# A change to a kernel

A Trainium2 kernel in raw Bass. Each change is traced through the code before it is run; then its result is given, and at the end why.

## The inputs

From the reference program:

~~~python
kernel_name = 'mk_xattn_ffn_d4_seqx_r8_e48c22'
~~~

The reference program's inputs, by name, type and shape:

~~~text
x: float32 [128, 64, 128]
ctx_1024: float32 [128, 64, 128]
mask_Bx1xSxS2_ff0: float32 [128, 1, 64, 64]
mask_SxS2_bk1: bool [64, 64]
L0_xattn_w_q: float32 [128, 128]
L0_xattn_w_k: float32 [128, 128]
L0_xattn_w_v: float32 [128, 128]
L0_xattn_w_o: float32 [128, 128]
L0_ffn_W: float32 [128, 128]
L0_ffn_Wp: float32 [32, 128]
L0_ffn_bp: float32 [32]
L0_ffn_sim: float32 [32, 4]
L0_ffn_temp: float32 [1]
L0_ffn_Wd0: float32 [1, 128]
L0_ffn_Wu0: float32 [128, 1]
L0_ffn_Wd1: float32 [2, 128]
L0_ffn_Wu1: float32 [128, 2]
L0_ffn_Wd2: float32 [4, 128]
L0_ffn_Wu2: float32 [128, 4]
L0_ffn_Wd3: float32 [8, 128]
L0_ffn_Wu3: float32 [128, 8]
L1_xattn_Wq: float32 [128, 128]
L1_xattn_Wk: float32 [128, 128]
L1_xattn_Wv: float32 [128, 128]
L1_xattn_bv: float32 [128]
L1_xattn_Wo: float32 [128, 128]
L1_xattn_bo: float32 [128]
L1_ffn_gate_w: float32 [16, 128]
L1_ffn_w1: float32 [16, 128, 64]
L1_ffn_w3: float32 [16, 128, 64]
L1_ffn_w2: float32 [16, 64, 128]
L2_xattn_wo_w: float32 [128, 128]
L2_xattn_wo_b: float32 [128]
L2_ffn_W_r: float32 [128, 128]
L2_ffn_W_k: float32 [128, 128]
L2_ffn_W_v: float32 [128, 128]
L2_ffn_mu_r: float32 [128]
L2_ffn_mu_k: float32 [128]
L3_xattn_Wq: float32 [128, 128]
L3_xattn_bq: float32 [128]
L3_xattn_Wk: float32 [128, 128]
L3_xattn_bk: float32 [128]
L3_xattn_Wv: float32 [128, 128]
L3_xattn_bv: float32 [128]
L3_xattn_Wo: float32 [128, 128]
L3_xattn_bo: float32 [128]
L3_ffn_wqkv: float32 [2, 128, 1536]
L3_ffn_q_scale: float32 [2, 64]
L3_ffn_k_scale: float32 [2, 64]
L3_ffn_wo: float32 [2, 512, 128]
L3_ffn_ln_g: float32 [2, 128]
L3_ffn_ln_b: float32 [2, 128]
L3_ffn_w1: float32 [2, 128, 682]
L3_ffn_b1: float32 [2, 682]
L3_ffn_w2: float32 [2, 341, 128]
L3_ffn_b2: float32 [2, 128]
~~~

## The kernel

This version passes the check below. Parts that the changes do not touch are left out, as marked.

~~~python
from contextlib import ExitStack
import numpy as np
import concourse.bass as bass
from concourse import mybir
F32 = mybir.dt.float32
ACT = mybir.ActivationFunctionType
ALU = mybir.AluOpType
AX = mybir.AxisListType.X
P = 128
S = 64
NSEQ = 128
TILES = NSEQ * S // P
GT = 4
GROUPS = TILES // GT
GTOK = GT * P
GSEQ = GTOK // S
# ... lines 17 to 28 left out
LHEADS, LD, LPAIRS = 8, 64, 4
# ... lines 30 to 46 left out
        self.sem, self.base, self.per, self.ahead = sem, 0, 0, 0
    def opens(self, per, ahead=0):
        self.per, self.ahead = per, ahead
# ... lines 50 to 52 left out
    def at(self, g, k):
        return g * self.per + (self.base + k)
def build_program(nc, w, x_in, ctx_t, mask_l2, mask_l3, out):
    with ExitStack() as ctx:
        def sb(name, shape, dt=F32):
            return ctx.enter_context(nc.sbuf_tensor(name, shape, dt))
        signals = {}
        def signal(name, per=0, ahead=0):
            if name not in signals:
                assert per == 0 or name in GROUP_SIGNALS, name
                signals[name] = Signal(ctx.enter_context(nc.semaphore(name)))
            signals[name].opens(per, ahead)
            return signals[name]
# ... lines 66 to 77 left out
        row_bias = {n: sb("b_" + n, [P, P]) for n in ("L1_o", "L2_o", "L3_o")}
        col_bias = {n: sb("b_" + n, [P, 1]) for n in ("L1_v", "L3_v", "L3_q", "L3_k")}
# ... lines 80 to 83 left out
        ci = [sb(f"ci{i}", [P, GSEQ, 2, S]) for i in range(2)]
        kblk = [sb(f"kblk{i}", [P, HEADS, GTOK]) for i in range(2)]
        q_t = [sb(f"q_t{i}", [P, GTOK]) for i in range(2)]
# ... lines 87 to 103 left out
        wide = [t[:, :, :].rearrange("p a b -> p (a b)")[:, i * GTOK:(i + 1) * GTOK]
# ... lines 105 to 120 left out
        w_mix = {n: sb("w_mix_" + n, [P, P]) for n in "rkv"}
        mu = {n: sb("mu_" + n, [P, 1]) for n in "rk"}
        one_less_mu = {n: sb("one_less_mu_" + n, [P, 1]) for n in "rk"}
# ... lines 124 to 143 left out
        ps_scores = [ctx.enter_context(nc.psum_tensor(f"ps_s{i}", [P, 2, 512], F32)) for i in range(2)]
        ps_pt = ctx.enter_context(nc.psum_tensor("ps_pt", [P, 2, 512], F32))
        ps_o = ctx.enter_context(nc.psum_tensor("ps_o", [P, 512], F32))
        ps_pj = ctx.enter_context(nc.psum_tensor("ps_pj", [P, 512], F32))
# ... lines 148 to 179 left out
        with nc.Block() as block:
            @block.sync
            def _(sp):
                for dst, src in loads:
                    sp.dma_start(dst, src).then_inc(loaded.sem, 16)
                sp.wait_ge(zeroed.sem, len(row_bias) + 3 + DEPTH)
                for dst, src in late_loads:
                    sp.dma_start(dst, src).then_inc(loaded_late.sem, 16)
# ... lines 188 to 207 left out
            def _(pool):
                zero_keys_and_values(pool, 1)
                pool.wait_ge(blanked[1].sem, 4)
                for n in GROUP_SIGNALS:
                    pool.sem_inc(signals[n].sem, 1)
# ... lines 213 to 244 left out
        pool_turn = signal("pool_turn")
# ... lines 246 to 252 left out
        xt_in_psum = signal("xt_in_psum")
        xt_ready = signal("xt_ready")
        added = signal("added")
# ... lines 256 to 266 left out
        def norm_stats(dve, g, shifted=None):
            for u in range(GT):
                rows = tile_of(g, u) if shifted is None else shifted[:, u, :]
                dve.bn_stats(bn[:, u, :], rows).then_inc(bn_done.sem, 1)
            dve.wait_ge(bn_done.sem, bn_done.at(g, GT))
            dve.tensor_tensor(mean[:, :], bn[:, :, 1], bn[:, :, 4], ALU.add).then_inc(bn_done.sem, 1)
            dve.tensor_tensor(mean_gap[:, :], bn[:, :, 1], bn[:, :, 4], ALU.subtract)\
               .then_inc(bn_done.sem, 1)
            dve.tensor_tensor(dev[:, :], bn[:, :, 2], bn[:, :, 5], ALU.add).then_inc(bn_done.sem, 1)
            dve.wait_ge(bn_done.sem, bn_done.at(g, GT + 3))
            dve.tensor_scalar(mean[:, :], mean[:, :], 0.5, None, ALU.mult).then_inc(bn_done.sem, 1)
            dve.tensor_tensor(mean_gap[:, :], mean_gap[:, :], mean_gap[:, :], ALU.mult)\
               .then_inc(bn_done.sem, 1)
            dve.tensor_scalar(dev[:, :], dev[:, :], 1.0 / P, LN_EPS, ALU.mult, ALU.add)\
               .then_inc(bn_done.sem, 1)
            dve.wait_ge(bn_done.sem, bn_done.at(g, GT + 6))
            dve.scalar_tensor_tensor(out=var_eps[:, :], in0=mean_gap[:, :], scalar=0.25,
                                     in1=dev[:, :], op0=ALU.mult, op1=ALU.add)\
               .then_inc(var_ready.sem, 1)
        def normalise(dve, g, shifted=None):
            dve.wait_ge(r0_ready.sem, r0_ready.at(g, 1))
            dve.tensor_tensor(r_sq[:, :], r0[:, :], r0[:, :], ALU.mult).then_inc(newton.sem, 1)
            dve.wait_ge(newton.sem, newton.at(g, 1))
            dve.tensor_tensor(r_sq[:, :], r_sq[:, :], var_eps[:, :], ALU.mult).then_inc(newton.sem, 1)
            dve.wait_ge(newton.sem, newton.at(g, 2))
            dve.tensor_scalar(r_sq[:, :], r_sq[:, :], -0.5, 1.5, ALU.mult, ALU.add)\
               .then_inc(newton.sem, 1)
            dve.wait_ge(newton.sem, newton.at(g, 3))
            dve.tensor_tensor(rstd[:, :], r0[:, :], r_sq[:, :], ALU.mult).then_inc(newton.sem, 1)
            dve.wait_ge(newton.sem, newton.at(g, 4))
            dve.wait_ge(xt_in_psum.sem, xt_in_psum.at(g, 0))
            for u in range(GT):
                rows = tile_of(g, u) if shifted is None else shifted[:, u, :]
                dve.tensor_scalar(x_norm[:, u, :], rows, mean[:, u:u + 1],
                                  rstd[:, u:u + 1], ALU.subtract, ALU.mult)\
                   .then_inc(x_norm_ready.sem, 1)
# ... lines 303 to 308 left out
        def root(pool, g):
            pool.wait_ge(var_ready.sem, var_ready.at(g, 1))
            pool.wait_ge(newton.sem, newton.at(g, 0))
            pool.tensor_tensor(r0[:, :], var_eps[:, :], minus_half[:, 0:GT], ALU.pow).then_inc(r0_ready.sem, 1)
        def transpose_x(pe, g):
            pe.wait_ge(x_norm_ready.sem, x_norm_ready.at(g, GT))
            for u in range(GT):
                last = pe.transpose(ps_pj[:, u * P:(u + 1) * P], x_norm[:, u, :], ident[:, :])
            last.then_inc(xt_in_psum.sem, 1)
        def run_groups_2(eng, body):
            with eng.Fori(0, GROUPS // 2 - 1) as pair:
                body(pair * 2, 0, True, True)
                body(pair * 2 + 1, 1, True, True)
            body(GROUPS - 2, 0, True, False)
            body(GROUPS - 1, 1, False, False)
        def cross_attention(name, scale, mask=None, mask_per_seq=None, project=True, relu=False):
# ... lines 325 to 357 left out
            with nc.Block() as block:
                @block.sync
                def _(sp):
                    def load(g, par, first):
                        if not first:
                            sp.wait_ge(v_in_psum.sem, v_in_psum.at(g - 1, 1))
                            sp.sem_inc(sp_turn.sem, 1)
                        src = ctx_t[:, bass.ds(g * GTOK, GTOK)].rearrange("p (b k) -> p b k", k=S)
                        for j in range(2):
                            sp.dma_start(ci[par][:, :, j, :], src).then_inc(c_loaded.sem, 16)
                    def load_mask(g, par, first):
                        if mask_per_seq is None:
                            return
                        if not first:
                            sp.wait_ge(mask_added.sem, mask_added.at(g - 1, 1))
                            sp.sem_inc(sp_turn.sem, 1)
                        sp.dma_start(mask2[par][:, :, :], mask_per_seq[:, bass.ds(g * GT, GT), :])\
                          .then_inc(m_loaded.sem, 16)
                    def place_keys(g, par, first):
# ... lines 377 to 380 left out
                        sp.sem_inc(sp_turn.sem, 1)
                        if not first:
                            sp.wait_ge(scored.sem, scored.at(g - 1, 1))
                            sp.sem_inc(sp_turn.sem, 1)
                        src = k_t[:, :] if project else ci[par][:, :, 0, :]
                        for h in range(HEADS):
                            rows = slice(h * HD, (h + 1) * HD)
                            dst = kblk[par][rows, h, :]
                            if not project:
                                dst = dst.rearrange("p (b k) -> p b k", k=S)
                            sp.dma_start(dst, src[rows]).then_inc(k_placed.sem, 16)
                    def body(g, par, ahead, ahead2):
                        if ahead2:
                            load(g + 2, par, False)
                            load_mask(g + 2, par, False)
                            place_keys(g + 2, par, False)
# ... lines 397 to 404 left out
                def _(pool):
                    if bv is None:
                        return
                    def body(g, par, ahead, ahead2):
                        pool.wait_ge(x_norm_ready.sem, x_norm_ready.at(g, GT))
                        pool.sem_inc(pool_turn.sem, 1)
                        rows = x[:, bass.ds(g * GT, GT), :]
                        pool.tensor_tensor(rows, rows, out_bias[name][:, :].unsqueeze(1).broadcast_to([P, GT, P]),
                                           ALU.add).then_inc(bias_added.sem, 1)
# ... lines 414 to 416 left out
                def _(dve):
# ... lines 418 to 454 left out
                    def add_residual(g, u):
                        if u == 0 and bv is not None:
                            dve.wait_ge(bias_added.sem, bias_added.at(g, 1))
                            dve.sem_inc(dve_turn.sem, 1)
# ... lines 459 to 463 left out
                        if relu:
                            dve.scalar_tensor_tensor(out=rows, in0=projected, scalar=0.0, in1=rows, op0=ALU.max,
                                                     op1=ALU.add).then_inc(added.sem, 1)
                        else:
                            dve.tensor_tensor(rows, projected, rows, ALU.add).then_inc(added.sem, 1)
# ... lines 469 to 503 left out
                def _(act):
                    act.preload_act_table_set(LN_EXP)
                    def keys(g):
# ... lines 507 to 510 left out
                        if bk is None:
                            act.activation(k_t[:, :], ps_pj[:, :], ACT.Copy).then_inc(kt_ready.sem, 1)
# ... lines 513 to 522 left out
                    def x_transposed(g, par, first):
                        act.wait_ge(xt_in_psum.sem, xt_in_psum.at(g, 1))
                        if project:
                            act.wait_ge(q_in_psum.sem, q_in_psum.at(g, 0))
                            act.activation(x_norm_t[:, :], ps_pj[:, :], ACT.Copy).then_inc(xt_ready.sem, 1)
                        else:
                            if not first:
                                act.wait_ge(scored.sem, scored.at(g - 1, 0))
                            act.activation(q_t[par][:, :], ps_pj[:, :], ACT.Copy).then_inc(xt_ready.sem, 1)
                    def queries(g, par, first):
# ... lines 533 to 537 left out
                        if bq is None:
                            act.activation(q_t[par][:, :], ps_pj[:, :], ACT.Copy).then_inc(qt_ready.sem, 1)
# ... lines 540 to 546 left out
                    def copy_turned(g, u):
                        act.wait_ge(turned.sem, turned.at(g, 2 + u + 1))
                        act.wait_ge(summed.sem, summed.at(g, u))
                        act.activation(probs_t[:, :, :], ps_pt[:, :, :].rearrange("p a (r t) -> p (a r) t", t=P),
                                       ACT.Copy).then_inc(pt_ready.sem, 1)
                    def o_transposed(g, u):
                        act.wait_ge(ot_in_psum.sem, ot_in_psum.at(g, u + 1))
                        act.activation(o_t[:, :], ps_pt[:, 0, 0:P], ACT.Copy).then_inc(ot_ready.sem, 1)
# ... lines 555 to 587 left out
                    if bv is not None:
                        act.wait_ge(bias_made.sem, 2)
                        act.activation(out_bias[name][:, :], projected, ACT.Copy).then_inc(bias_made.sem, 1)
# ... lines 591 to 593 left out
                def _(pe):
                    pe.sem_inc(turned.sem, 2)
# ... lines 596 to 607 left out
                    def project_q(g):
                        if not project:
                            return
                        pe.wait_ge(xt_ready.sem, xt_ready.at(g, 1))
                        pe.matmul(ps_pj[:, :], wq[:, :], x_norm_t[:, :], start=True, stop=True)\
                          .then_inc(q_in_psum.sem, 1)
                    def project_v(g, par, c):
# ... lines 615 to 620 left out
                        for b in range(4):
                            twice = ci[par][:, 4 * c + b, :, :].rearrange("p j k -> p (j k)")
                            dst = ps_pj[:, b * P:(b + 1) * P]
# ... lines 624 to 644 left out
                    def turn_probs(g, u):
                        pe.wait_ge(exp_ready.sem, exp_ready.at(g, u + 1))
                        flat = probs[u % 2][:, :, :].rearrange("p h k -> p (h k)")
# ... lines 648 to 656 left out
                    def weigh_values(g, u, par):
# ... lines 658 to 662 left out
                        pe.wait_ge(added.sem, added.at(g, max(u - 1, 0)))
# ... lines 664 to 676 left out
                    def body(g, par, ahead, ahead2):
# ... lines 678 to 706 left out
                        pe.wait_ge(added.sem, added.at(g, GT - 1))
# ... lines 708 to 724 left out
        def run_groups(eng, body):
            with eng.Fori(0, GROUPS - 2, 2) as g:
                body(g, 0, True)
                body(g + 1, 1, True)
            body(GROUPS - 2, 0, True)
            body(GROUPS - 1, 1, False)
        class Steps:
            def __init__(self, eng, sig, g, k=0):
                self.eng, self.sig, self.g, self.k = eng, sig, g, k
            def __call__(self, ins):
                self.k += 1
                ins.then_inc(self.sig.sem, 1)
                self.eng.wait_ge(self.sig.sem, self.sig.at(self.g, self.k))
        def copy_x_transposed(act, g, par, used, used_value):
            act.wait_ge(xt_in_psum.sem, xt_in_psum.at(g, 1))
            if used is not None:
                act.wait_ge(used.sem, used_value)
            act.activation(q_t[par][:, :], ps_pj[:, :], ACT.Copy).then_inc(xt_ready.sem, 1)
# ... lines 743 to 790 left out
        def low_rank_experts():
# ... lines 792 to 802 left out
            with nc.Block() as block:
                @block.tensor
                def _(pe):
                    def turn_and_route(g, par, first=False):
                        if not first:
                            pe.wait_ge(xt_ready.sem, xt_ready.at(g - 1, 1))
                        transpose_x(pe, g)
                        pe.wait_ge(xt_ready.sem, xt_ready.at(g, 1))
# ... lines 811 to 817 left out
                    def base(g, par):
                        pe.wait_ge(added.sem, added.at(g, 0))
# ... lines 820 to 833 left out
                    def body(g, par, ahead, ahead2):
                        base(g, par)
                        up(g)
                        if ahead2:
                            turn_and_route(g + 2, par)
# ... lines 839 to 842 left out
                def _(act):
# ... lines 844 to 853 left out
                    def body(g, par, ahead, ahead2):
                        act.wait_ge(gates_in_psum.sem, gates_in_psum.at(g, 1))
                        act.wait_ge(y_done.sem, y_done.at(g, 0))
                        act.activation(gates_t[:, :], ps_pt[:, 1, :], ACT.Copy).then_inc(gates_t_ready.sem, 1)
                        if ahead:
                            route_exps(g + 1)
                        if ahead2:
                            copy_x_transposed(act, g + 2, par, y_done, y_done.at(g, 1))
# ... lines 862 to 871 left out
                def _(dve):
                    def col(t, i):
                        return small[t][:, :, i]
                    def choose(g, more):
# ... lines 876 to 925 left out
                        while step.k < 25:
                            step.k += 1
                            dve.sem_inc(chain.sem, 1)
                    def body(g, par, ahead, ahead2):
                        if ahead:
                            choose(g + 1, ahead2)
                        dve.wait_ge(y_done.sem, y_done.at(g, 1))
                        flat = window_of(g)
                        dve.tensor_tensor(flat, ps_o[:, :], flat, ALU.add).then_inc(added.sem, 1)
# ... lines 935 to 939 left out
        def mixture():
# ... lines 941 to 962 left out
            with nc.Block() as block:
                @block.tensor
                def _(pe):
                    pe.sem_inc(mixed.sem, SLOTS)
                    def router(g, par):
                        pe.wait_ge(xt_ready.sem, xt_ready.at(g, 1))
# ... lines 969 to 972 left out
                    def transpose_gates(g):
                        pe.wait_ge(gates_ready.sem, gates_ready.at(g, 3))
                        for u in range(GT):
                            last = pe.transpose(ps_pj[:, u * P:(u + 1) * P], gates[:, u, :], ident[:, :])
                        last.then_inc(gates_in_psum.sem, 1)
                    def hidden(g, c, par):
                        s = c % 2
                        pe.wait_ge(silu_done.sem, silu_done.at(g, c + 1))
                        pe.matmul(bank_g[s], w_1[:, 2 * c:2 * c + 2, :].rearrange("p e i -> p (e i)"),
                                  q_t[par][:, :], start=True, stop=True)
                        pe.wait_ge(times_up.sem, times_up.at(g, c + 1))
                        pe.matmul(bank_u[s], w_3[:, 2 * c:2 * c + 2, :].rearrange("p e i -> p (e i)"),
                                  q_t[par][:, :], start=True, stop=True)
# ... lines 986 to 990 left out
                    def mix(g, c):
                        pe.wait_ge(weighted.sem, weighted.at(g, c + 3))
                        if c == 0:
                            pe.wait_ge(added.sem, added.at(g, 0))
                        for u in range(GT):
                            last = pe.matmul(ps_o[:, u * P:(u + 1) * P], hid[c % SLOTS][:, u * P:(u + 1) * P],
# ... lines 997 to 999 left out
                    def body(g, par, ahead, ahead2):
                        for c in range(2, EC):
                            hidden(g, c, par)
                            mix(g, c - 2)
                            if ahead and c == 2:
                                transpose_x(pe, g + 1)
                            if ahead and c == 3:
                                router(g + 1, 1 - par)
                            if ahead and c == 7:
                                transpose_gates(g + 1)
                        for c in range(2):
                            if ahead:
                                hidden(g + 1, c, 1 - par)
                            mix(g, EC - 2 + c)
# ... lines 1014 to 1018 left out
                    run_groups_2(pe, body)
                @block.scalar
                def _(act):
                    act.preload_act_table_set(LN_EXP)
                    act.sem_inc(silu_done.sem, 2)
# ... lines 1024 to 1026 left out
                    def copy_gates(g, par):
                        act.wait_ge(gates_in_psum.sem, gates_in_psum.at(g, 1))
                        act.activation(gates_t16[par][:, :], ps_pj[:, :], ACT.Copy).then_inc(gates_t_ready.sem, 1)
# ... lines 1030 to 1033 left out
                    def body(g, par, ahead, ahead2):
                        for c in range(2, EC):
                            silu(g, c)
                            if ahead and c == 2:
                                copy_x_transposed(act, g + 1, 1 - par, hidden_in_psum, hidden_in_psum.at(g, 0))
                            if ahead and c == 4:
                                exps(g + 1)
                        if ahead:
                            copy_gates(g + 1, 1 - par)
                            for c in range(2):
                                silu(g + 1, c)
                    copy_x_transposed(act, 0, 0, None, 0)
# ... lines 1046 to 1049 left out
                    run_groups_2(act, body)
                @block.gpsimd
                def _(pool):
                    root(pool, 0)
                    root(pool, 1)
                    run_groups_2(pool, lambda g, par, ahead, ahead2: root(pool, g + 2) if ahead2 else None)
                @block.vector
                def _(dve):
                    dve.sem_inc(times_up.sem, 2)
                    dve.sem_inc(weighted.sem, 2)
                    lg, pick, eq = small["c"][:, :, :], small["d"][:, :, :], small["e"][:, :, :]
                    def compare(g):
                        step = Steps(dve, chain, g)
                        dve.wait_ge(router_in_psum.sem, router_in_psum.at(g, 1))
                        dve.tensor_copy(lg, ps_pj[:, 0:GT * EXPERTS].rearrange("p (u e) -> p u e", u=GT))\
                           .then_inc(router_copied.sem, 1)
                        dve.wait_ge(router_copied.sem, router_copied.at(g, 1))
                        dve.sem_inc(dve_turn.sem, 1)
# ... lines 1068 to 1076 left out
                    def choose(g):
                        step = Steps(dve, chain, g, 3)
                        src, at = "e", 1
                        for dst in ("f", "g", "f", "g"):
                            step(dve.tensor_copy(small[dst][:, :, 0:at], small[src][:, :, 0:at]))
                            step(dve.tensor_tensor(small[dst][:, :, at:], small[src][:, :, at:],
                                                   small[src][:, :, 0:EXPERTS - at], ALU.add))
                            src, at = dst, 2 * at
# ... lines 1085 to 1117 left out
                        dve.tensor_tensor(h, h, bank_s[c % 2], ALU.mult).then_inc(weighted.sem, 1)
                    def body(g, par, ahead, ahead2):
                        for c in range(2, EC):
                            combine(g, c)
                            if ahead2 and c == 2:
                                norm_stats(dve, g + 2)
                            if ahead and c == 3:
                                compare(g + 1)
                            if ahead and c == 4:
                                choose(g + 1)
                            if ahead and c == 5:
                                weigh(g + 1)
                            if ahead2 and c == 6:
                                normalise(dve, g + 2)
                        if ahead:
                            for c in range(2):
                                combine(g + 1, c)
                        dve.wait_ge(mixed.sem, mixed.at(g, EC + SLOTS))
                        flat = window_of(g)
                        dve.tensor_tensor(flat, ps_o[:, :], flat, ALU.add).then_inc(added.sem, 1)
                    norm_stats(dve, 0)
                    normalise(dve, 0)
                    compare(0)
                    choose(0)
                    weigh(0)
                    norm_stats(dve, 1)
                    normalise(dve, 1)
                    for c in range(2):
                        combine(0, c)
                    run_groups_2(dve, body)
# ... lines 1148 to 1249 stand in the diff
            half = P // 2
            def load(g, par):
                rows = bass.ds(g * GT, GT)
                sp.dma_start(hi[par][:, :, 0:half], x[:, rows, 0:half]).then_inc(shift_loaded.sem, 16)
                for b in range(2):
                    sp.dma_start(hi[par][b * S + 1:(b + 1) * S, :, half:P],
                                 x[b * S:(b + 1) * S - 1, rows, half:P]).then_inc(shift_loaded.sem, 16)
                if last:
                    sp.dma_start(parked[par], out[:, rows, :]).then_inc(shift_loaded.sem, 16)
            def body(g, par, ahead):
                if ahead:
                    sp.wait_ge(xt_in_psum.sem, xt_in_psum.at(g, 1))
                    sp.sem_inc(sp_turn.sem, 1)
                    load(g + 1, 1 - par)
            sp.wait_ge(first_rows.sem, 4)
            load(0, 0)
            run_groups(sp, body)
        result_out = signal("result_out")
        first_rows = signal("first_rows")
        tables = signal("tables")
        def prepare_layers():
            with nc.Block() as block:
                @block.gpsimd
                def _(pool):
                    for i in range(2):
                        for b in range(2):
                            pool.memset(hi[i][b * S:b * S + 1, :, P // 2:P], 0.0).then_inc(first_rows.sem, 1)
                @block.vector
                def _(dve):
                    for i in range(2):
# ... lines 1280 to 1291 left out
        def normalise_residual():
# ... lines 1293 to 1298 left out
            bn_all = wide[0][:, 0:TILES * 6].rearrange("p (t s) -> p t s", s=6)
            mean_, gap_, dev_, log_, root_, work_ = (wide[1][:, i * TILES:(i + 1) * TILES] for i in range(6))
# ... lines 1301 to 1356 left out
        def local_attention(l):
# ... lines 1358 to 1361 left out
            squared = signal("l_squared", 2 * GT)
# ... lines 1363 to 1385 left out
            bank_qk = [ps_scores[0][:, i, :] for i in range(2)]
            bank_v = ps_scores[1]
            bank_s, bank_t = ps_pt[:, 0, :], ps_pt[:, 1, :]
            sq = [wide[0], wide[1]]
# ... lines 1390 to 1392 left out
            with nc.Block() as block:
# ... lines 1394 to 1397 left out
                def _(pe):
                    def transpose_window(g, par):
                        pe.wait_ge(shift_loaded.sem, shift_loaded.at(g, 48))
                        for u in range(GT):
                            last = pe.transpose(ps_pj[:, u * P:(u + 1) * P], hi[par][:, u, :], ident[:, :])
                        last.then_inc(xt_in_psum.sem, 1)
                    def project_qk(g, n, par):
                        h = q_t[(par + n // GT) % 2][:, n % GT * P:(n % GT + 1) * P]
                        if n % GT == 0:
                            pe.wait_ge(xt_ready.sem, xt_ready.at(g + n // GT, 1))
# ... lines 1408 to 1411 left out
                    def project_v(g, n, par, first=False):
                        h = q_t[(par + n // GT) % 2][:, n % GT * P:(n % GT + 1) * P]
                        if not first:
                            pe.wait_ge(v_copied.sem, v_copied.at(g, 4 * n - 4))
                        pe.matmul(bank_v[:, n % 2, :], h, w_qkv[l][:, 2 * INNER:3 * INNER], start=True, stop=True)\
# ... lines 1417 to 1463 left out
                    def project_o(g, u):
                        pe.wait_ge(ot_copied.sem, ot_copied.at(g, u + 1))
                        pe.wait_ge(added.sem, added.at(g, u))
# ... lines 1467 to 1470 left out
                    def body(g, par, ahead):
                        for u in range(GT):
                            if ahead or u + 2 < GT:
                                project_qk(g, u + 2, par)
                            pe.wait_ge(added.sem, added.at(g, u))
# ... lines 1476 to 1478 left out
                            if ahead and u == 1:
                                pe.wait_ge(xt_ready.sem, xt_ready.at(g + 1, 1))
# ... lines 1481 to 1498 left out
                def _(act):
                    act.preload_act_table_set(LN_EXP)
                    def copy_window(g, par, first):
                        act.wait_ge(xt_in_psum.sem, xt_in_psum.at(g, 1))
                        if not first:
                            act.wait_ge(v_in_psum.sem, v_in_psum.at(g - 1, 0))
                        act.activation(q_t[par][:, :], ps_pj[:, :], ACT.Copy).then_inc(xt_ready.sem, 1)
                    def squares(g, n, i):
                        act.wait_ge(qk_in_psum.sem, qk_in_psum.at(g, 2 * n + i + 1))
                        act.wait_ge(norms.sem, norms.at(g, 3 * n))
                        act.activation(sq[i][:, :], bank_qk[i], ACT.Square).then_inc(squared.sem, 1)
# ... lines 1510 to 1524 left out
                    def copy_qk(g, n):
                        act.wait_ge(qk_turned.sem, qk_turned.at(g, 2 * n + 1))
                        act.wait_ge(scored.sem, scored.at(g, n))
                        act.activation(qt[:, :], ps_pj[:, :], ACT.Copy).then_inc(q_copied.sem, 1)
                        act.wait_ge(qk_turned.sem, qk_turned.at(g, 2 * n + 2))
                        for j in range(2):
                            rows = slice(j * S, (j + 1) * S)
                            act.activation(kp[rows, :, :, j, :],
                                           bank_s[rows, :].rearrange("p (r b k) -> p r b k", r=LPAIRS, b=2),
                                           ACT.Copy).then_inc(k_copied.sem, 1)
# ... lines 1535 to 1537 left out
                    def copy_pt(g, u):
                        act.wait_ge(turned.sem, turned.at(g, u + 1))
                        act.wait_ge(summed.sem, summed.at(g, u))
                        act.activation(pt[:, :], bank_t[:, :], ACT.Copy).then_inc(pt_copied.sem, 1)
                    def copy_ot(g, u):
                        act.wait_ge(ot_in_psum.sem, ot_in_psum.at(g, u + 1))
                        act.wait_ge(y_ready.sem, y_ready.at(g, u))
                        act.activation(ot[:, :], bank_t[:, :], ACT.Copy).then_inc(ot_copied.sem, 1)
                    def body(g, par, ahead):
                        for u in range(GT):
                            two = ahead or u + 2 < GT
                            if two:
                                squares(g, u + 2, 0)
                            exponentials(g, u)
                            if two:
                                squares(g, u + 2, 1)
                            if ahead and u == 1:
                                copy_window(g + 1, 1 - par, False)
                            copy_pt(g, u)
                            if ahead or u + 1 < GT:
                                copy_qk(g, u + 1)
                            if two:
                                roots(g, u + 2)
                            copy_ot(g, u)
                            if two:
                                copy_v(g, u + 2, False)
# ... lines 1564 to 1572 left out
                def _(pool):
                    def unite(g, n):
                        def add(i):
                            a, b_ = part[n % 2][i][0][:, :], part[n % 2][i][1][:, :]
                            pool.wait_ge(products.sem, products.at(g, 6 * n + 3 * i + 3))
                            pool.tensor_tensor(a, a, b_, ALU.add).then_inc(rotated.sem, 1)
# ... lines 1579 to 1583 left out
                        pool.sem_inc(pool_turn.sem, 1)
# ... lines 1585 to 1593 left out
                    def body(g, par, ahead):
                        for u in range(GT):
                            if ahead or u + 2 < GT:
                                unite(g, u + 2)
# ... lines 1598 to 1601 left out
                def _(dve):
                    def rotate(g, n, i, first):
                        src = bank_qk[i].rearrange("p (h d) -> p h d", d=LD)
                        a, b_ = (part[n % 2][i][m][:, :].rearrange("p (h d) -> p h d", d=LD) for m in range(2))
                        def table(m, lo, width):
                            return rot[l][:, m, lo:lo + width].unsqueeze(1).broadcast_to([P, LHEADS, width])
                        dve.wait_ge(squared.sem, squared.at(g, 2 * n + i + 1))
# ... lines 1609 to 1615 left out
                    def sum_squares(g, n, i):
                        dve.wait_ge(squared.sem, squared.at(g, 2 * n + i + 1))
# ... lines 1618 to 1647 left out
                    def residual(g, u):
                        dve.wait_ge(y_ready.sem, y_ready.at(g, u + 1))
                        dve.tensor_tensor(tile_of(g, u), tile_of(g, u), ps_pj[:, 0:P], ALU.add)\
                           .then_inc(added.sem, 1)
                    def body(g, par, ahead):
                        for u in range(GT):
                            two = ahead or u + 2 < GT
                            softmax(g, u)
                            if u:
                                residual(g, u - 1)
                            if two:
                                rotate(g, u + 2, 0, False)
                            sums(g, u)
                            if two:
                                sum_squares(g, u + 2, 0)
                                sum_squares(g, u + 2, 1)
                                clip(g, u + 2)
                            divide(g, u)
                            if two:
                                rotate(g, u + 2, 1, False)
                        residual(g, GT - 1)
# ... lines 1669 to 1675 left out
        def gated_mlp(l):
# ... lines 1677 to 1688 left out
            with nc.Block() as block:
# ... lines 1690 to 1693 left out
                def _(pe):
                    def body(g, par, ahead):
                        pe.wait_ge(xt_ready.sem, xt_ready.at(g, 1))
# ... lines 1697 to 1704 left out
                        pe.wait_ge(added.sem, added.at(g, 0))
# ... lines 1706 to 1718 left out
                def _(act):
                    act.preload_act_table_set("gelu_and_others")
                    def copy_normed(g, par, wait_use):
                        act.wait_ge(xt_in_psum.sem, xt_in_psum.at(g, 1))
                        if wait_use:
                            act.wait_ge(a_in_psum.sem, a_in_psum.at(g - 1, 0))
                        act.activation(q_t[par][:, :], ps_pj[:, :], ACT.Identity, scale=ln_gb[l][:, 0:1],
                                       bias=ln_gb[l][:, 1:2]).then_inc(xt_ready.sem, 1)
                    def body(g, par, ahead):
                        for c, (at, m) in enumerate(HC):
                            act.wait_ge(g_in_psum.sem, g_in_psum.at(g, c + 1))
                            act.wait_ge(y_done.sem, y_done.at(g, 0))
                            act.activation(wide[3 + c][0:m, :], bank_g[c % 2][0:m, :], ACT.Gelu,
                                           bias=b_up1[l][0:m, NC + c:NC + c + 1]).then_inc(gelu_done.sem, 1)
                        if ahead:
                            copy_normed(g + 1, 1 - par, True)
# ... lines 1735 to 1737 left out
                def _(pool):
                    def body(g, par, ahead):
                        if ahead:
                            root(pool, g + 1)
                        if last:
                            pool.wait_ge(added.sem, added.at(g, 1))
                            pool.sem_inc(pool_turn.sem, 1)
                            rows = bass.ds(g * GT, GT)
                            pool.dma_start(out[:, rows, :], x[:, rows, :]).then_inc(result_out.sem, 16)
# ... lines 1747 to 1751 left out
                def _(dve):
                    def body(g, par, ahead):
# ... lines 1754 to 1756 left out
                        flat = window_of(g)
# ... lines 1758 to 1772 left out
                        dve.tensor_tensor(flat, ps_o[:, :], flat, ALU.add).then_inc(added.sem, 1)
# ... lines 1774 to 1787 left out
        mu_ready = signal("mu_ready")
# ... lines 1789 to 1822 left out
        for c, (at, m) in enumerate(HC):
# ... lines 1824 to 1827 left out
    for c, (at, m) in enumerate(HC):
# ... lines 1829 to 1879 left out
~~~

## The check

Each version is built for the chip and then run in the instruction-level simulator with its race detector on. The run must end, and the outputs must be finite and agree with the reference within bounds. A version can fail by a data race, a semaphore race, a deadlock, NaN or inf, wrong values, a read of memory that it has not written, or a refusal by the build. The simulator fills memory that was never written with NaN and refuses most reads of bytes that still belong to an earlier tile. The race detector takes semaphore waits and drains, with what follows from them, as order. Queue order serves between TensorE's matmuls and transposes, except in the row-tile case below; on another engine it does not order a compute instruction's write after an earlier compute instruction's read, whatever the distance. It also counts as data races, when nothing orders them, two engines on one PSUM bank and 32-partition quadrant, reads included; two matmuls from different row tiles of one tiling mode into one bank and quadrant; and two Pool instructions in which different Q7 cores both read or both write the same 16 partitions, the cores being counted from each operand's start partition. A wait on an engine's compute instruction covers its earlier compute instructions. Most reads of SBUF or PSUM bytes last written under another tensor's name are refused, padding included.

## Change 1, to the kernel above

~~~diff
--- before.py
+++ after.py
@@ -1148,102 +1148,127 @@
             close_stage()
         def channel_mix():
             open_front(1, root_on_pool=True)
-            damped = signal("damped", 2)
-            blended = signal("blended", 4)
             rk_in_psum = signal("rk_in_psum", 2)
             relu_done = signal("relu_done", 1)
             squared = signal("squared", 1)
             v_done = signal("v_done", 1)
             sig = signal("sig", 1)
             gated_v = signal("gated_v", 1)
-            bank_r, bank_k, bank_v = ps_scores[0][:, 0, :], ps_scores[1][:, 0, :], ps_o[:, :]
-            blend = {"r": wide[0], "k": wide[1]}
-            k_act, gate, damp = wide[2], wide[3], {"r": wide[4], "k": wide[5]}
+            mix_ready = signal("mix_ready")
+            bank_k = [ps_scores[i][:, 0, :] for i in range(2)]
+            bank_r = [ps_scores[i][:, 1, :] for i in range(2)]
+            bank_v = ps_o[:, :]
+            k_act, gate = wide[0:2], wide[2:4]
+            w_now = {"k": wide[4][:, 0:P], "r": wide[4][:, P:2 * P]}
+            w_past = {"k": wide[4][:, 2 * P:3 * P], "r": wide[4][:, 3 * P:4 * P]}
+            padded = [t[:, :, :, :].rearrange("p b j k -> p (b j k)")[:, 0:GSEQ * (S + 1)]
+                      .rearrange("p (b t) -> p b t", t=S + 1) for t in ci]
             with nc.Block() as block:
                 @block.tensor
                 def _(pe):
-                    def body(g, par, ahead):
-                        pe.wait_ge(blended.sem, blended.at(g, 4))
-                        pe.wait_ge(relu_done.sem, relu_done.at(g, 0))
-                        pe.matmul(bank_k, w_mix["k"][:, :], blend["k"][:, :], start=True, stop=True)\
-                          .then_inc(rk_in_psum.sem, 1)
-                        pe.wait_ge(sig.sem, sig.at(g, 0))
+                    def first_half(g, par):
+                        pe.wait_ge(xt_ready.sem, xt_ready.at(g, 1))
+                        pe.wait_ge(relu_done.sem, relu_done.at(g - 1, 0))
+                        now, past = padded[par][:, :, 1:S + 1], padded[par][:, :, 0:S]
+                        out_k = bank_k[par].rearrange("p (b t) -> p b t", t=S)
+                        pe.matmul(out_k, w_now["k"], now, start=True, stop=False)
+                        pe.matmul(out_k, w_past["k"], past, start=False, stop=True).then_inc(rk_in_psum.sem, 1)
+                        pe.wait_ge(sig.sem, sig.at(g - 1, 0))
                         for u in range(GT):
-                            last = pe.matmul(bank_r[:, u * P:(u + 1) * P], blend["r"][:, u * P:(u + 1) * P],
-                                             w_mix["r"][:, :], start=True, stop=True)
+                            dst = bank_r[par][:, u * P:(u + 1) * P]
+                            pe.matmul(dst, now[:, 2 * u:2 * u + 2, :], w_now["r"], start=True, stop=False)
+                            last = pe.matmul(dst, past[:, 2 * u:2 * u + 2, :], w_past["r"], start=False, stop=True)
                         last.then_inc(rk_in_psum.sem, 1)
+                    def second_half(g, par):
                         pe.wait_ge(squared.sem, squared.at(g, 1))
                         pe.wait_ge(gated_v.sem, gated_v.at(g, 0))
                         for u in range(GT):
-                            last = pe.matmul(bank_v[:, u * P:(u + 1) * P], k_act[:, u * P:(u + 1) * P],
+                            last = pe.matmul(bank_v[:, u * P:(u + 1) * P], k_act[par][:, u * P:(u + 1) * P],
                                              w_mix["v"][:, :], start=True, stop=True)
                         last.then_inc(v_done.sem, 1)
-                        if ahead:
-                            transpose_x(pe, g + 1)
-                    transpose_x(pe, 0)
-                    run_groups(pe, body)
+                    def turn(g):
+                        pe.wait_ge(xt_ready.sem, xt_ready.at(g, 0))
+                        transpose_x(pe, g)
+                    def body(g, par, ahead, ahead2):
+                        if ahead:
+                            first_half(g + 1, 1 - par)
+                        if ahead2:
+                            turn(g + 2)
+                        second_half(g, par)
+                    pe.wait_ge(mix_ready.sem, 8)
+                    turn(0)
+                    first_half(0, 0)
+                    turn(1)
+                    run_groups_2(pe, body)
                 @block.scalar
                 def _(act):
                     act.preload_act_table_set("sigmoid_and_others")
-                    def body(g, par, ahead):
+                    def place(g, par):
+                        act.wait_ge(xt_in_psum.sem, xt_in_psum.at(g, 1))
+                        act.wait_ge(rk_in_psum.sem, rk_in_psum.at(g - 1, 0))
+                        act.activation(padded[par][:, :, 1:S + 1],
+                                       ps_pj[:, :].rearrange("p (b t) -> p b t", t=S), ACT.Copy)\
+                           .then_inc(xt_ready.sem, 1)
+                    def gates_of(g, par):
+                        act.wait_ge(rk_in_psum.sem, rk_in_psum.at(g, 1))
+                        act.wait_ge(v_done.sem, v_done.at(g - 1, 0))
+                        act.activation(k_act[par], bank_k[par], ACT.Relu).then_inc(relu_done.sem, 1)
                         act.wait_ge(rk_in_psum.sem, rk_in_psum.at(g, 2))
-                        act.wait_ge(added.sem, added.at(g, 0))
-                        act.activation(gate[:, :], bank_r, ACT.Sigmoid).then_inc(sig.sem, 1)
-                        if ahead:
-                            copy_x_transposed(act, g + 1, 1 - par, blended, blended.at(g, 4))
-                    copy_x_transposed(act, 0, 0, None, 0)
-                    run_groups(act, body)
+                        act.wait_ge(added.sem, added.at(g - 1, 0))
+                        act.activation(gate[par], bank_r[par], ACT.Sigmoid).then_inc(sig.sem, 1)
+                    def body(g, par, ahead, ahead2):
+                        if ahead:
+                            gates_of(g + 1, 1 - par)
+                        if ahead2:
+                            place(g + 2, par)
+                    act.wait_ge(mix_ready.sem, 8)
+                    place(0, 0)
+                    gates_of(0, 0)
+                    place(1, 1)
+                    run_groups_2(act, body)
                 @block.gpsimd
                 def _(pool):
-                    def body(g, par, ahead):
-                        if ahead:
-                            root(pool, g + 1)
+                    def square(g, par):
                         pool.wait_ge(relu_done.sem, relu_done.at(g, 1))
-                        pool.tensor_tensor(k_act[:, :], k_act[:, :], k_act[:, :], ALU.mult).then_inc(squared.sem, 1)
+                        pool.sem_inc(pool_turn.sem, 1)
+                        pool.tensor_tensor(k_act[par], k_act[par], k_act[par], ALU.mult).then_inc(squared.sem, 1)
+                    def body(g, par, ahead, ahead2):
+                        if ahead:
+                            square(g + 1, 1 - par)
+                        if ahead2:
+                            root(pool, g + 2)
                     root(pool, 0)
-                    run_groups(pool, body)
+                    root(pool, 1)
+                    square(0, 0)
+                    run_groups_2(pool, body)
                 @block.vector
                 def _(dve):
-                    def blend_rows(g, par):
-                        dve.wait_ge(xt_ready.sem, xt_ready.at(g, 1))
-                        dve.wait_ge(rk_in_psum.sem, rk_in_psum.at(g, 0))
-                        n = q_t[par][:, :].rearrange("p (b t) -> p b t", t=S)
-                        for c in "kr":
-                            dve.tensor_scalar(damp[c][:, :], q_t[par][:, :], one_less_mu[c][:, 0:1], None, ALU.mult)\
-                               .then_inc(damped.sem, 1)
-                        dve.wait_ge(damped.sem, damped.at(g, 2))
-                        for c in "kr":
-                            b_ = blend[c][:, :].rearrange("p (b t) -> p b t", t=S)
-                            d_ = damp[c][:, :].rearrange("p (b t) -> p b t", t=S)
-                            dve.scalar_tensor_tensor(out=b_[:, :, 1:S], in0=n[:, :, 1:S], scalar=mu[c][:, 0:1],
-                                                     in1=d_[:, :, 0:S - 1], op0=ALU.mult, op1=ALU.add)\
-                               .then_inc(blended.sem, 1)
-                            dve.tensor_scalar(b_[:, :, 0], n[:, :, 0], mu[c][:, 0:1], None, ALU.mult)\
-                               .then_inc(blended.sem, 1)
-                    def body(g, par, ahead):
-                        if ahead:
-                            norm_stats(dve, g + 1)
-                        dve.wait_ge(rk_in_psum.sem, rk_in_psum.at(g, 1))
-                        dve.wait_ge(v_done.sem, v_done.at(g, 0))
-                        dve.tensor_scalar(k_act[:, :], bank_k, 0.0, None, ALU.max).then_inc(relu_done.sem, 1)
-                        if ahead:
-                            normalise(dve, g + 1)
+                    def body(g, par, ahead, ahead2):
+                        if ahead2:
+                            norm_stats(dve, g + 2)
                         dve.wait_ge(v_done.sem, v_done.at(g, 1))
                         dve.wait_ge(sig.sem, sig.at(g, 1))
-                        dve.tensor_tensor(gate[:, :], gate[:, :], bank_v, ALU.mult).then_inc(gated_v.sem, 1)
+                        dve.tensor_tensor(gate[par], gate[par], bank_v, ALU.mult).then_inc(gated_v.sem, 1)
+                        if ahead2:
+                            normalise(dve, g + 2)
                         dve.wait_ge(gated_v.sem, gated_v.at(g, 1))
                         flat = window_of(g)
-                        dve.tensor_tensor(flat, gate[:, :], flat, ALU.add).then_inc(added.sem, 1)
-                        if ahead:
-                            blend_rows(g + 1, 1 - par)
+                        dve.tensor_tensor(flat, gate[par], flat, ALU.add).then_inc(added.sem, 1)
                     for c in "rk":
                         dve.tensor_scalar(one_less_mu[c][:, :], mu[c][:, :], -1.0, 1.0, ALU.mult, ALU.add)\
-                           .then_inc(mu_ready.sem, 1)
-                    dve.wait_ge(mu_ready.sem, 2)
-                    norm_stats(dve, 0)
-                    normalise(dve, 0)
-                    blend_rows(0, 0)
-                    run_groups(dve, body)
+                           .then_inc(mix_ready.sem, 1)
+                    for i in range(2):
+                        dve.memset(padded[i][:, :, 0:1], 0.0).then_inc(mix_ready.sem, 1)
+                    dve.wait_ge(mix_ready.sem, 4)
+                    for c in "rk":
+                        dve.tensor_scalar(w_now[c], w_mix[c][:, :], mu[c][:, 0:1], None, ALU.mult)\
+                           .then_inc(mix_ready.sem, 1)
+                        dve.tensor_scalar(w_past[c], w_mix[c][:, :], one_less_mu[c][:, 0:1], None, ALU.mult)\
+                           .then_inc(mix_ready.sem, 1)
+                    for g in range(2):
+                        norm_stats(dve, g)
+                        normalise(dve, g)
+                    run_groups_2(dve, body)
             close_stage()
         shift_loaded = signal("shift_loaded")
         def move_shifted(sp, last=False):
~~~

### Trace

**Step 1. Hunks, in order.**
- Signals: `damped` and `blended` are no longer opened; `mix_ready` (per 0) is new.
- Banks: `bank_k[i]` is bank 0 of `ps_scores[i]`, `bank_r[i]` is bank 1, and `bank_v` stays `ps_o`.
- SBUF: `k_act` is `wide[0:2]`, `gate` is `wide[2:4]`, and four P-wide weights fill `wide[4]`. `padded` views the first 8·65 = 520 of 1024 floats in each `ci`.
- PE: `first_half`, `second_half`, `turn`, and a body looking two groups ahead.
- ACT: `place` copies `ps_pj` into `padded`; `gates_of` does Relu and Sigmoid.
- Pool: `square(g + 1)` and `root(g + 2)`.
- DVE: blends removed, weights prepared, `norm_stats(g + 2)` and `normalise(g + 2)` in the body.

**Step 2. Preparation on DVE.** Two `one_less_mu` writes and two column memsets give `mix_ready` 4, and `dve.wait_ge(mix_ready.sem, 4)` precedes the four weight products. The total is 8. PE and ACT both wait for 8, so `w_now`, `w_past` and column 0 of each padded row are written before use. `one_less_mu` is read as a pointer scalar only after the wait. This closes.

**Step 3. Padded window.** `place` writes `padded[par][:, :, 1:S + 1]`, and column 0 holds zeros. `past` reads columns 0..63 and `now` reads 1..64. All those bytes were written under `ci`. The highest element is 7·65 + 64 = 519, inside 520. Reuse: `place(2)` waits `rk_in_psum.at(1, 0)`, which is both increments of group 0, so its matmuls have finished reading.

**Step 4. Operand shapes.** `out_k` is [P, 8, 64], 512 fp32 in one bank, which meets the one-bank rule. The stationary `now[:, 2 * u:2 * u + 2, :]` has two free dimensions, 65 apart, with 128 columns in all. The Trainium skill does not say that such a stationary operand is refused. This stays a small build risk.

**Step 5. Accumulation.** In `bank_r[par]`, each 128-column slice runs start then accumulate before the next slice starts. The next start clears the whole bank's written-bits, as the Trainium skill's PSUM page states, but the previous slice is already complete. `out_k` is one group. Values are sound: scaling the weight rows by mu and 1-mu equals the old blend, with the zero first column giving no past term.

**Step 6. Bank conflicts.** Does PE overwrite a bank still being read? For g = 2, `relu_done.at(1, 0)` means Relu of group 0 is done, and `sig.at(1, 0)` the same for `bank_r`. For `ps_o`, `gated_v.at(g, 0)` means group g-1 has been consumed. For `ps_pj`, `turn(g)` waits `xt_ready.at(g, 0)`. Every reader is released first.

**Step 7. First-trip values.** `first_half(0, 0)` waits `relu_done.at(-1, 0)`, which is base - 1. `place(0, 0)` waits `rk_in_psum.at(-1, 0)`, which is base - 2. The base comes from left-out lines. A negative immediate could be refused or pass trivially; the printed lines do not decide it.

**Step 8. SBUF reuse.** `gates_of(2)` writes `k_act[0]` after `v_done.at(1, 0)`, when group 0's value matmuls are done, and `gate[0]` after `added.at(1, 0)`. `square` waits `relu_done.at(g, 1)`, and PE waits `squared.at(g, 1)`. In the DVE prologue, `norm_stats(1)` follows `normalise(0)`. Its writes of `mean` come after the `bn_done` wait on group 1's `bn_stats`, which covers the earlier reads. No race is seen here.

**Step 9. Prologue order.** DVE does `norm_stats(0)`, `normalise(0)`, `norm_stats(1)`, then `normalise(1)`, whose `xt_in_psum.at(1, 0)` is met by `turn(0)`. PE does `turn(0)`, `first_half(0, 0)` after `place(0, 0)`, then `turn(1)` after `normalise(1)`. Pool's `root(1)` waits for `newton.at(1, 0)`, group 0's four steps. ACT does `gates_of(0, 0)`, then `place(1, 1)`, and Pool does `square(0, 0)`. All complete, with groups 0 and 1 normalised and turned.

**Step 10. First loop trip, g = 0, both look-ahead flags true.** Can PE reach `second_half(0)`?
- PE: `first_half(1, 1)` gets `xt_ready.at(1, 1)` from `place(1, 1)` and proceeds. Next is `turn(2)`. Its `xt_ready.at(2, 0)` holds, then `transpose_x` issues `pe.wait_ge(x_norm_ready.sem, x_norm_ready.at(g, GT))` with g = 2. That needs 12 normalised tiles past the base; DVE has signalled 8.
- DVE: `norm_stats(2)` runs, then `dve.wait_ge(v_done.sem, v_done.at(g, 1))` with g = 0. Only after it and the gate product comes `normalise(dve, g + 2)`, which would supply the missing four.
- `v_done` for group 0 comes only from `second_half(0, 0)`, and PE's body places it after `turn(2)`.

The cycle is: PE `turn(2)` needs DVE `normalise(2)`, which sits behind the wait on `v_done` of group 0, which needs PE `second_half(0)`, which sits behind `turn(2)`.

**Step 11. Does any other line break the cycle?** `x_norm_ready` rises only in `normalise`, and the printed prologue calls it for g = 0 and 1. `v_done` rises only in `second_half`; no engine primes either here. Both queues handle their waits in program order, so neither can pass its blocked wait. In the old body DVE normalised g + 1 before waiting for `v_done` of g, and PE transposed after its value matmuls, so the old order had no such loop.

**Step 12. Other engines at the stop.** ACT finishes `gates_of(1, 1)` and blocks in `place(2, 0)` on `xt_in_psum.at(2, 1)`. Pool does `square(1)` and `root(2)`, then waits in the next body. Neither produces what PE or DVE lacks.

**Step 13. Weighing.** The cycle of step 10 should be met on every schedule at the first trip of the loop. The possible earlier failures are a refusal of the negative first-trip wait or of the two-dimensional stationary operand, both unsupported by the printed lines. No race was found before the stall. The forecast is a deadlock between PE and DVE.

Verdict before the run: it deadlocks (chance of passing: 3 in 100).

### Result

The version was refused by the build.

~~~text
AssertionError: matmul: the stationary operand (lhsT) lowers to [[1024, 128], [65, 2], [1, 64]], which must be a [K, M] pattern with exactly one free dimension (got 3 dims including the partition dim); slice or rearrange lhsT so its free dims merge (the compiler back end: "RHS AP can only have one free dimension")
  line 1826, in build_program: channel_mix()
  line 1167, in channel_mix: @block.tensor
  line 1200, in _: first_half(0, 0)
  line 1179, in first_half: pe.matmul(dst, now[:, 2 * u:2 * u + 2, :], w_now["r"], start=True, stop=False)
~~~

## Trying a fix

The message refuses a `lhsT` with three dims where two are allowed: `[1024, 128]` is the partition step, `[65, 2]` the two sequences and `[1, 64]` their tokens. `padded` gives each sequence S + 1 = 65 columns, so `now[:, 2 * u:2 * u + 2, :]` cannot merge into 128 columns. The `past` slice on the next matmul has the same slip. Step 4 named only a small risk. A repair must supply both operands with mergeable columns; dense tiles, `q_t[par]` and a shifted copy in `ci`, do so without splitting matmuls. Behind the refusal waits step 10's deadlock: `turn(g + 2)` precedes `second_half(g, par)`, so these are exchanged. Step 7's waits below base are skipped for group 0, which has no earlier user in this block.

~~~diff
--- before.py
+++ after.py
@@ -1162,21 +1162,22 @@
             w_now = {"k": wide[4][:, 0:P], "r": wide[4][:, P:2 * P]}
             w_past = {"k": wide[4][:, 2 * P:3 * P], "r": wide[4][:, 3 * P:4 * P]}
-            padded = [t[:, :, :, :].rearrange("p b j k -> p (b j k)")[:, 0:GSEQ * (S + 1)]
-                      .rearrange("p (b t) -> p b t", t=S + 1) for t in ci]
+            shifted = [t[:, :, :, :].rearrange("p b j k -> p (b j k)")[:, 0:GTOK] for t in ci]
             with nc.Block() as block:
                 @block.tensor
                 def _(pe):
-                    def first_half(g, par):
+                    def first_half(g, par, first=False):
                         pe.wait_ge(xt_ready.sem, xt_ready.at(g, 1))
-                        pe.wait_ge(relu_done.sem, relu_done.at(g - 1, 0))
-                        now, past = padded[par][:, :, 1:S + 1], padded[par][:, :, 0:S]
-                        out_k = bank_k[par].rearrange("p (b t) -> p b t", t=S)
-                        pe.matmul(out_k, w_now["k"], now, start=True, stop=False)
-                        pe.matmul(out_k, w_past["k"], past, start=False, stop=True).then_inc(rk_in_psum.sem, 1)
-                        pe.wait_ge(sig.sem, sig.at(g - 1, 0))
+                        if not first:
+                            pe.wait_ge(relu_done.sem, relu_done.at(g - 1, 0))
+                        now, past = q_t[par][:, :], shifted[par]
+                        pe.matmul(bank_k[par], w_now["k"], now, start=True, stop=False)
+                        pe.matmul(bank_k[par], w_past["k"], past, start=False, stop=True)\
+                          .then_inc(rk_in_psum.sem, 1)
+                        if not first:
+                            pe.wait_ge(sig.sem, sig.at(g - 1, 0))
                         for u in range(GT):
                             dst = bank_r[par][:, u * P:(u + 1) * P]
-                            pe.matmul(dst, now[:, 2 * u:2 * u + 2, :], w_now["r"], start=True, stop=False)
-                            last = pe.matmul(dst, past[:, 2 * u:2 * u + 2, :], w_past["r"], start=False, stop=True)
+                            pe.matmul(dst, q_t[par][:, u * P:(u + 1) * P], w_now["r"], start=True, stop=False)
+                            last = pe.matmul(dst, past[:, u * P:(u + 1) * P], w_past["r"], start=False, stop=True)
                         last.then_inc(rk_in_psum.sem, 1)
                     def second_half(g, par):
@@ -1193,10 +1194,10 @@
                         if ahead:
                             first_half(g + 1, 1 - par)
+                        second_half(g, par)
                         if ahead2:
                             turn(g + 2)
-                        second_half(g, par)
                     pe.wait_ge(mix_ready.sem, 8)
                     turn(0)
-                    first_half(0, 0)
+                    first_half(0, 0, True)
                     turn(1)
                     run_groups_2(pe, body)
@@ -1204,16 +1205,20 @@
                 def _(act):
                     act.preload_act_table_set("sigmoid_and_others")
-                    def place(g, par):
+                    def place(g, par, first=False):
                         act.wait_ge(xt_in_psum.sem, xt_in_psum.at(g, 1))
-                        act.wait_ge(rk_in_psum.sem, rk_in_psum.at(g - 1, 0))
-                        act.activation(padded[par][:, :, 1:S + 1],
-                                       ps_pj[:, :].rearrange("p (b t) -> p b t", t=S), ACT.Copy)\
+                        if not first:
+                            act.wait_ge(rk_in_psum.sem, rk_in_psum.at(g - 1, 0))
+                        act.activation(q_t[par][:, :], ps_pj[:, :], ACT.Copy)
+                        act.activation(shifted[par].rearrange("p (b t) -> p b t", t=S)[:, :, 1:S],
+                                       ps_pj[:, :].rearrange("p (b t) -> p b t", t=S)[:, :, 0:S - 1], ACT.Copy)\
                            .then_inc(xt_ready.sem, 1)
-                    def gates_of(g, par):
+                    def gates_of(g, par, first=False):
                         act.wait_ge(rk_in_psum.sem, rk_in_psum.at(g, 1))
-                        act.wait_ge(v_done.sem, v_done.at(g - 1, 0))
+                        if not first:
+                            act.wait_ge(v_done.sem, v_done.at(g - 1, 0))
                         act.activation(k_act[par], bank_k[par], ACT.Relu).then_inc(relu_done.sem, 1)
                         act.wait_ge(rk_in_psum.sem, rk_in_psum.at(g, 2))
-                        act.wait_ge(added.sem, added.at(g - 1, 0))
+                        if not first:
+                            act.wait_ge(added.sem, added.at(g - 1, 0))
                         act.activation(gate[par], bank_r[par], ACT.Sigmoid).then_inc(sig.sem, 1)
                     def body(g, par, ahead, ahead2):
@@ -1223,6 +1228,6 @@
                             place(g + 2, par)
                     act.wait_ge(mix_ready.sem, 8)
-                    place(0, 0)
-                    gates_of(0, 0)
+                    place(0, 0, True)
+                    gates_of(0, 0, True)
                     place(1, 1)
                     run_groups_2(act, body)
@@ -1259,5 +1264,6 @@
                            .then_inc(mix_ready.sem, 1)
                     for i in range(2):
-                        dve.memset(padded[i][:, :, 0:1], 0.0).then_inc(mix_ready.sem, 1)
+                        dve.memset(shifted[i].rearrange("p (b t) -> p b t", t=S)[:, :, 0:1], 0.0)\
+                           .then_inc(mix_ready.sem, 1)
                     dve.wait_ge(mix_ready.sem, 4)
                     for c in "rk":
~~~

Every stationary slice now has 128 adjacent columns. `xt_ready` sits on the second of the two copies and covers the first; column 0 of each shifted sequence keeps its zero. With `second_half(g, par)` ahead of `turn(g + 2)`, DVE receives `v_done` and can normalise the next group, so no cycle remains in the printed waits. The risks are left-out uses of `ci` or `wide`, the left-out signal bases, and a race that the refusal hid. A pass is more likely than not. Chance of passing: 77 in 100.

The patched version passed the check.

The run confirms that the build accepts the dense operands and that the patched version as a whole passes the check; it was not run on a chip. It cures the fault. The exchange of `second_half` and `turn`, and the skipped waits of group 0, were not tested alone. By the printed waits the exchange breaks the cycle of step 10; that the skips are needed is not shown. The patch gives up the single `padded` copy, adds an ACT copy per group, and lets `turn(g + 2)` no longer precede `second_half(g, par)`. No other printed matmul of the change needs mending.

## Why change 1 failed

The deciding rule comes from the message: the stationary operand must be a [K, M] pattern with exactly one free dimension. The `out_k` matmuls took the gapped views as moving operands, and the build had already passed both when it stopped. Before the change, `blend["r"][:, u * P:(u + 1) * P]` was a contiguous run of columns and met the rule.

On a chip. The build refuses this version, so no program exists and nothing reaches a chip.

The trace in hindsight. Step 4 met the deciding operand, counted "two free dimensions, 65 apart", and still closed with "a small build risk". That no rule against a shape has been found does not show that the build accepts it. The printed widths, S + 1 against S, already showed that the dimensions cannot merge.

Step 13 then ranked the deadlock first, although a build refusal precedes any run. It also called the stationary refusal "unsupported by the printed lines".

The cycle of steps 10 to 12 holds by the code, but no run showed it. The patched version puts `second_half(g, par)` before `turn(g + 2)` and does not have it.

Step 7's negative offsets did not stop the build before this matmul: the `relu_done` and `sig` waits of `first_half(0, 0)` came earlier. Their effect in a run is not shown, since the patched version skips them with `first`.

To carry over. When a change makes a padded or strided view the stationary operand of a matmul, lower the slice to [step, count] pairs and check that its free dimensions merge into one. Do this before weighing any fault that needs a run.
